# A change to a kernel

A Trainium2 kernel in raw Bass. Each change is traced through the code before it is run; then its result is given, and at the end why.

## The inputs

From the reference program:

~~~python
kernel_name = 'mk_seq_postln_d1_jaxref_r4_3b8f8a'
~~~

The reference program's inputs, by name, type and shape:

~~~text
L0_attn_hidden_states: float32 [8, 512, 512]
L0_attn_in_proj_w: float32 [2048, 512]
L0_attn_conv_w: float32 [1024, 4]
L0_attn_conv_b: float32 [1024]
L0_attn_x_proj_w: float32 [64, 1024]
L0_attn_dt_proj_w: float32 [1024, 32]
L0_attn_dt_proj_b: float32 [1024]
L0_attn_A_log: float32 [1024, 16]
L0_attn_D: float32 [1024]
L0_attn_out_proj_w: float32 [512, 1024]
L0_ffn_gate_w: float32 [8, 512]
L0_ffn_expert_w: float32 [8, 512, 512]
L0_ffn_expert_b: float32 [8, 512]
~~~

## The kernel

This version passes the check below. Parts that the changes do not touch are left out, as marked.

~~~python
from contextlib import ExitStack
import concourse.bass as bass
from concourse import mybir
ALU = mybir.AluOpType
ACT = mybir.ActivationFunctionType
F32 = mybir.dt.float32
U32 = mybir.dt.uint32
I32 = mybir.dt.int32
AX = mybir.AxisListType
P = 128
NB = 8
L = 512
DM = 512
DI = 2 * DM
NS = 16
RANK = DM // 16
TAPS = 4
NE = 8
TOP = 2
KD = DM // P
ND = DI // P
NT = L // P
KX = RANK + 2 * NS
HALF = DI // DM
EPS = 1e-5
TILES = (TOP * L + NE * (P - 1)) // P
FORI = 3
USES_BANK = ("z", "yT", "out", "x1T", "gate", "count", "rank", "wT", "bias", "xsT", "moe", "x", "xproj", "Ct", "yinit", "dt")
QUARTERS = ND // 2
STEPS = NS * QUARTERS
NH = HALF * NT
BANKS = 3
Z_SLOTS = 4
def each(name, n):
    return [(name, j) for j in range(n)]
def by_half(name):
    return [(name, h, t) for h in range(HALF) for t in range(NT)]
EPI = [("load_res",)] + by_half("out") + by_half("yT") + by_half("z") + [("ln1",), ("ln1x",)] + each("x1T", NT) \
    + [("gate",), ("count",), ("rank",), ("place",)] + each("scatter", NT) + [("load_E",), ("route",), ("wT",)] + each("xsT", TILES) \
    + each("bias", NT) + each("moe", TILES) + each("gather", NT) + each("combine", NT) + [("ln2",), ("ln2x",), ("store",)]
PRO = [("load_hx",)] + each("x", ND) + each("sig", ND) + [("load_hz",)] + each("xproj", 2) + [("Ct",)] + each("skip", ND) + each("yinit", ND) + each("dt", ND)
def needs(x):
    name, k = x[0], x[-1] if len(x) == 2 else 0
    i = x[1] * NT + x[2] if len(x) == 3 else None
    def half(name, i):
        return (name, i // NT, i % NT)
    if name == "z":
        return [(half("yT", i - Z_SLOTS), 0), (half("z", i - 1), 2 if i == NT else 0)]
    if name == "yT":
        return [(half("z", i), 3), (half("out", i - 4), 0)]
    if name == "out":
        return [(half("yT", i), 2), (half("out", i - 1), 2 if i == NT else 0)]
    return {
        "ln1": [(half("out", HALF * NT - 1), 1)], "ln1x": [(("ln1",), 3)], "x1T": [(("ln1x",), 1 + (k > 1))], "gate": [(("x1T", NT - 1), 2)],
        "count": [(("gate",), 3)], "rank": [(("count",), 0)], "place": [(("rank",), 1)], "scatter": [(("place",), 2 + (k == NT - 1))],
        "load_E": [(("place",), 1)], "route": [(("place",), 1)], "wT": [(("route",), 1)],
        "bias": [(("wT",), 2), (("scatter", NT - 1), 3), (("bias", k - 1), 3)] if name == "bias" else [],
        "xsT": [(("scatter", NT - 1), 3), (("xsT", k - 2), 2), (("moe", k - 4), 0)] if name == "xsT" else [],
        "moe": [(("xsT", k), 2), (("moe", k - 2), 2)] if name == "moe" else [],
        "gather": [(("moe", TILES - 1), 4)], "combine": [(("gather", NT - 1), 3 + k // 2)], "ln2": [(("combine", NT - 1), 0)],
        "ln2x": [(("ln2",), 2)], "store": [(("ln2x",), 0)],
        "load_hx": [(half("z", HALF * NT - 1), 0)], "load_hz_e": [(half("z", HALF * NT - 1), 0)],
        "x": [(("load_hx",), 3), (("x", k - 1), 1), (("x", k - 2), 3)] if name == "x" else [],
        "sig": [(("x", k), 4)], "load_hz": [(("x", ND - 1), 0)], "xproj": [(("sig", ND - 1), 4)], "Ct": [(("xproj", 1), 2)],
        "yinit": [(("skip", k), 2)] if name == "yinit" else [],
        "skip": [(("sig", ND - 2 + k), 5) if k < 2 else (("yinit", k - 2), 1)] if name == "skip" else [],
        "dt": [(("xproj", 1), 2), (("yinit", ND - 1), 1), (("dt", k - 1), 1), (("dt", k - 2), 3)] if name == "dt" else [],
    }.get(name, [])
SHARES = {"z": 4, "x": 4, "out": 4, "moe": 4, "xproj": 4}
COST = {"yT": 0.5, "x1T": 0.5, "xsT": 0.5, "yinit": 0.5, "gate": 0.4, "count": 0.1, "rank": 0.2, "Ct": 0.1}
ROOM = 4.2
LAG = {
    "act": {"sig": 0, "skip": 0, "gate": 2, "ln1": 2},
    "dve": {"x": 2, "z": 2, "ln1": 0, "ln1x": 0, "place": 0, "route": 0, "combine": 0, "ln2": 0, "ln2x": 0},
    "pool": {"sig": 2, "scatter": 0, "gather": 0, "dt": 4},
}
DEFAULT_LAG = {"sp": 0, "act": 1, "dve": 1, "pool": 1}
def plan(pieces):
    shares, through, waiting, over, at = [], {}, list(pieces), 0.0, 0
    while waiting:
        room, row = ROOM + min(over, 0.0), []
        ready = True
        while ready and room > 0:
            ready = [x for x in waiting if all(p not in pieces or (p in through and through[p] + d <= at) for p, d in needs(x))][:1]
            for x in ready:
                started = sum(1 for r in shares + [row] for y, _ in r if y == x)
                for share in range(started, SHARES.get(x[0], 1)):
                    if room <= 0:
                        break
                    if x[0] in USES_BANK:
                        row.append((x, share))
                        room -= COST.get(x[0], 1.0)
                else:
                    waiting.remove(x)
                    through[x] = at
                    continue
                waiting.remove(x)
                waiting.insert(0, x)
        over = room
        shares.append(row)
        at += 1
    return shares, through
class Segment:
    def __init__(self, pieces, blocks, next_blocks, steps=STEPS):
        self.shares, self.through = plan(pieces)
        self.steps = steps
        self.use = {x: k for k, x in enumerate(x for row in self.shares for x, share in row if share == 0)}
        self.blocks = blocks
        self.place = {x: (s, k) for s in range(2) for k, x in enumerate(blocks[s])}
        self.after = {x: (blocks[s] + next_blocks[s:s + 1])[k + 1:k + 2] for x, (s, k) in self.place.items()}
    def parts(self, engine):
        rows = [[] for _ in range(self.steps or 1)]
        if engine == "pe":
            parts = [(at, x) for at, row in enumerate(self.shares) for x in row]
        else:
            parts = sorted(((at + LAG.get(engine, {}).get(x[0], DEFAULT_LAG[engine]), x) for x, at in self.through.items()), key=lambda p: p[0])
        for at, x in parts:
            rows[min(len(rows) - 1, at)].append(x)
        return rows
def slots(*parts):
    return [sum([p[s] for p in parts], []) for s in range(2)]
W_ZO = [[("Wz", 0), ("Wz", 1)], [("Wo", 0), ("Wo", 1)]]
W_X = [[("Wx", 0)], [("Wx", 1)]]
W_E = [[("We", k) for k in range(1, TILES, 2)], [("We", k) for k in range(0, TILES, 2)]]
FIRST_X, FIRST_ZO = [("Wx", 0), ("Wx", 1)], [("Wz", 0), ("Wo", 0)]
LATE = each("skip", ND) + each("yinit", ND) + each("dt", ND)
FULL = EPI[:EPI.index(("xsT", 0))] + PRO[:PRO.index(LATE[0])] + EPI[EPI.index(("xsT", 0)):] + LATE
SEG_FIRST = Segment([x for x in PRO if x != ("load_hz",)], W_X, FIRST_X, 0)
SEG_PRO = Segment(PRO, W_X, FIRST_ZO)
SEG_FULL = Segment(FULL, slots(W_ZO, W_X, W_E), FIRST_ZO)
SEG_EPI = Segment(EPI + [("load_hz_e",)], slots(W_ZO, W_E), FIRST_ZO)
SEG_LAST = Segment(EPI, slots(W_ZO, W_E), [], 0)
PRO_USES, EPI_USES = len(SEG_PRO.use) // BANKS, len(SEG_EPI.use) // BANKS
PRO_W, EPI_W = [len(x) for x in SEG_PRO.blocks], [len(x) for x in SEG_EPI.blocks]
assert len(SEG_PRO.use) == BANKS * PRO_USES and len(SEG_EPI.use) == BANKS * EPI_USES
def block_of(piece):
    name = piece[0]
    if name == "z":
        return ("Wz", piece[1]), piece[2] == NT - 1
    if name == "out":
        return ("Wo", piece[1]), piece[2] == NT - 1
    if name == "moe":
        return ("We", piece[1]), True
    if name == "x":
        return ("Wx", piece[1] // KD), piece[1] % KD == KD - 1
    return None, False
LAST_READER = {block_of(x)[0]: x for x in PRO + EPI if block_of(x)[1]}
class When:
    def __init__(self, seg, b, odd, bank_base, w_base):
        self.seg, self.b, self.odd = seg, b, odd
        self.e, self.p = b - 1, b + 1
        self.bank_base, self.w_base = bank_base, w_base
    def bank(self, piece):
        k = self.seg.use[piece]
        return k % BANKS, self.bank_base + k // BANKS + 1
    def weights(self, block):
        s, k = self.seg.place[block]
        return s, self.w_base[s] + (k + 1)
def periods(engine, period, last):
    def w_base(pros, epis):
        return [pros * PRO_W[s] + epis * EPI_W[s] for s in range(2)]
# ... lines 162 to 171 left out
def build(nc, hid, hidT, w_inT, conv_w, conv_b, w_xT, w_dtT, dt_b, A_log, D, w_outT, gateT, w_expT, exp_b, ident_c, before_c, ramp_c, out):
    with ExitStack() as ctx:
        def sb(name, shape, dt=F32):
            return ctx.enter_context(nc.sbuf_tensor(name, shape, dt))
        def sem(name):
            return ctx.enter_context(nc.semaphore(name))
        def pair(name):
            return [sem(f"{name}{s}") for s in range(2)]
# ... lines 180 to 183 left out
        ident = sb("ident", [P, P])
        before = sb("before", [P, P])
# ... lines 186 to 189 left out
        dtb = sb("dtb", [P, ND])
        dskip = sb("dskip", [P, ND])
# ... lines 192 to 195 left out
        xpre = [sb(f"xpre{s}", [P, L + TAPS - 1]) for s in range(2)]
        rows = sb("rows", [KX + NE, L])
        xdbl, wTs = rows[0:KX, :], rows[KX:KX + NE, :]
        side = [sb(f"side{s}", [P, L]) for s in range(2)]
# ... lines 200 to 204 left out
        Ct = [sb(f"Ct{s}", [P, NT, NS]) for s in range(2)]
# ... lines 206 to 218 left out
        hits = sb("hits", [P, NT, NE])
        gap = sb("gap", [P, NT])
        eg = sb("eg", [P, NT])
        den = sb("den", [P, NT])
        mix = sb("mix", [P, NT, TOP])
        hit_w = sb("hit_w", [P, NT, TOP, NE])
        wt = sb("wt", [P, NT, NE])
        over = sb("over", [P, NE, NT])
        tiles = sb("tiles", [P, NE])
        end = sb("end", [P, NE])
        begin = sb("begin", [P, NE])
        row = sb("row", [P, NT, NE])
        hit_row = sb("hit_row", [P, NT, TOP, NE])
        place = sb("place", [P, NT, TOP], U32)
        past = sb("past", [1, TILES, NE])
        owner = sb("owner", [1, TILES])
        tile_expert = sb("tile_expert", [1, TILES], I32)
        ysb = [sb("ysb", [P, DM])[:, :], xpre[1][:, TAPS - 1:]]
        zy = [xpre[0][:, TAPS - 1:], xpre[1][:, TAPS - 1:], zs[0][:, :], zs[1][:, :]]
        dA = [ctx.enter_context(nc.psum_tensor(f"dA{s}", [P, L], F32)) for s in range(2)]
        hTp = [ctx.enter_context(nc.psum_tensor(f"hTp{s}", [P, DM], F32)) for s in range(3)]
        bank = [ctx.enter_context(nc.psum_tensor(f"bank{s}", [P, 512], F32)) for s in range(BANKS)]
        b_dram = nc.dram_tensor("b_scratch", (NB, NS, L), F32).ap()
        xs_dram = nc.dram_tensor("sorted_tokens", (TILES * P, DM), F32).ap()
        ys_dram = nc.dram_tensor("sorted_results", (TILES * P, DM), F32).ap()
        const_in = sem("const_in")
        negA_ready = sem("negA_ready")
        pads_ready = sem("pads_ready")
        w_loaded = pair("w_loaded")
        hidT_in = sem("hidT_in")
        res_in = sem("res_in")
        bank_full = [sem(f"bank_full{s}") for s in range(BANKS)]
        bank_taken = [sem(f"bank_taken{s}") for s in range(BANKS)]
        tap_done = sem("tap_done")
        conv_done = sem("conv_done")
        sig_step = sem("sig_step")
        x_ready = sem("x_ready")
        xd_ready = sem("xd_ready")
        b_stored = sem("b_stored")
        b_loaded = pair("b_loaded")
        sp_step = sem("sp_step")
        sp_ready = sem("sp_ready")
        delta_ready = sem("delta_ready")
        u_ready = sem("u_ready")
        exp_done = sem("exp_done")
# ... lines 264 to 290 left out
        seen, seen_sp, seen_pool = sem("seen"), sem("seen_sp"), sem("seen_pool")
        def tok(t):
            return slice(t * P, (t + 1) * P)
        def block_src(block):
            kind, h = block
            cols = slice(h * DM, (h + 1) * DM)
            if kind == "Wx":
                src = w_inT[:, cols]
            elif kind == "Wz":
                src = w_inT[:, DI + h * DM:DI + (h + 1) * DM]
            elif kind == "Wo":
                src = w_outT[cols, :]
            else:
                src = w_expT[h]
            return src.rearrange("(k p) n -> p k n", p=P)
        NCONST = 12
        def tile_slot(k):
            return k % 2, k // 2 + 1, (TILES + 1 - k % 2) // 2
        def choices(t):
            return tokT[:, t, :], (zs[0][:, :], zs[1][:, :], ysb[0], xpre[0][:, TAPS - 1:])[t]
        blk = ctx.enter_context(nc.Block())
        @blk.sync
        def _(sync):
# ... lines 314 to 324 left out
            sync.wait_ge(pads_ready, 5)
            sync.dma_start(xs_dram.rearrange("(k p) c -> p k c", p=P), ysb[0].unsqueeze(1).broadcast_to((P, TILES, DM))).then_inc(xs_zeroed, 16)
            def load_B(b, n):
                sync.dma_start(Bbc[n % 2][:, :], b_dram[b, n:n + 1, :].broadcast_to((P, L))).then_inc(b_loaded[n % 2], 16)
            def load_expert(w, k):
                sync.sem_inc(seen_sp, 1)
                e = sync.value_load(tile_expert[0:1, k:k + 1], min_val=0, max_val=NE - 1)
                s = w.weights(("We", k))[0]
                sync.dma_start(wslot[s][:, :, :], block_src(("We", e))).then_inc(w_loaded[s], 16)
            def load_tokens(k):
                s = k % 2
                sync.dma_start(zs[s][:, :], xs_dram[k * P:(k + 1) * P, :]).then_inc(xs_in[s], 16)
            def piece(w, x):
# ... lines 338 to 357 left out
                elif name == "store":
                    for t in range(NT):
                        sync.wait_ge(out_ready, w.e * NT + (t + 1))
                        sync.dma_start(out[w.e, tok(t), :], res[:, t, :]).then_inc(out_stored, 16)
                elif name == "load_E":
                    sync.wait_ge(owner_ready, w.e + 1)
# ... lines 364 to 396 left out
            def period(w):
                for step, pieces in enumerate(w.seg.parts("sp")):
                    n, q = step // QUARTERS, step % QUARTERS
                    if w.seg.steps and q == 0:
                        if not (w.seg is SEG_PRO and n == 0):
                            sync.wait_ge(dbu_done, w.b * (NS * ND) + n * ND)
                        if n + 1 < NS:
                            load_B(w.b, n + 1)
                        elif w.seg is not SEG_EPI:
                            load_B(w.p, 0)
                    for x in pieces:
                        piece(w, x)
                if w.seg is SEG_FIRST:
                    sync.wait_ge(b_stored, 16)
                    load_B(w.p, 0)
# ... lines 412 to 414 left out
        def _(pe):
            def accumulate(dst, lhs, rhs, n, share=None):
                for k in range(n) if share is None else range(n * share // 4, n * (share + 1) // 4):
                    mm = nc.tensor.matmul(dst, lhs(k), rhs(k), start=(k == 0), stop=(k == n - 1))
                return mm
            def state_part(G, n, i, first):
                g, t = i // NT, i % NT
                if t == 0:
                    pe.wait_ge(scan_done, G * ND + (g + 1) * KD)
                if not (first and n == 0 and i < 3):
                    pe.wait_ge(acc_done, G * NH + (i - 2 if i >= 3 else (-1, 0, -2)[i]))
                for j in range(KD):
                    mm = nc.tensor.transpose(hTp[i % 3][:, tok(j)], hst[n % 2][:, g * KD + j, tok(t)], ident[:, :])
                mm.then_inc(hT_done, 1)
            def piece(w, x, share):
                name = x[0]
                s, v = w.bank(x)
                ps = bank[s]
                if share == 0 and not (isinstance(v, int) and v == 1):
                    pe.wait_ge(bank_taken[s], v - 1)
                block, used_up = block_of(x)
                if block:
                    slot_w, loads = w.weights(block)
                    W = wslot[slot_w]
                    if share == 0:
                        pe.wait_ge(w_loaded[slot_w], loads * 16)
                if name == "x":
                    j = x[1]
                    if j == 0 and share == 0:
                        pe.wait_ge(hidT_in, 16 if w.seg is SEG_FIRST else w.p * 32)
                    mm = accumulate(ps[:, :], lambda k: W[:, k, tok(j % KD)], lambda k: hT[:, k, :], KD, share)
                elif name == "xproj":
                    c = slice(x[1] * (L // 2), (x[1] + 1) * (L // 2))
                    if share == 0:
                        pe.wait_ge(x_ready, w.p * ND + ND)
                    mm = accumulate(ps[0:KX, c], lambda k: w_x[:, k, :], lambda k: u[1 - w.odd][:, k, c], ND, share)
                elif name == "Ct":
                    sx, vx = w.bank(("xproj", 1))
                    pe.wait_ge(bank_taken[sx], vx)
                    for t in range(NT):
                        mm = nc.tensor.matmul(ps[:, t * NS:(t + 1) * NS], xdbl[0:KX, tok(t)], ident[0:KX, RANK + NS:KX], start=True, stop=True)
                elif name == "yinit":
                    j = x[1]
                    pe.wait_ge(xd_ready, w.p * ND + (j + 1))
                    for t in range(NT):
                        mm = nc.tensor.transpose(ps[:, tok(t)], side[j % 2][:, tok(t)], ident[:, :])
                elif name == "dt":
                    j = x[1]
                    mm = nc.tensor.matmul(ps[:, :], w_dt[:, j * P:(j + 1) * P], xdbl[0:RANK, :], start=True, stop=True)
                elif name == "z":
                    t = x[2]
                    if x[1] == 0 and t == 0 and share == 0:
                        pe.wait_ge(hidT_in, 2 * NB * 16 if w.seg is SEG_LAST else w.e * 32 + 48)
                    mm = accumulate(ps[:, :], lambda k: hT[:, k, tok(t)], lambda k: W[:, k, :], KD, share)
                elif name == "yT":
                    h, t = x[1], x[2]
                    pe.wait_ge(yg_done, w.e * (HALF * NT) + (h * NT + t + 1))
                    for k in range(KD):
                        mm = nc.tensor.transpose(ps[:, tok(k)], zy[t][:, tok(k)], ident[:, :])
                elif name == "out":
                    h, t = x[1], x[2]
                    sy, vy = w.bank(("yT", h, t))
                    if share == 0:
                        pe.wait_ge(bank_taken[sy], vy)
                    mm = accumulate(ps[:, :], lambda k: tokT[:, k, tok(t)], lambda k: W[:, k, :], KD, share)
                elif name == "x1T":
                    t = x[1]
                    pe.wait_ge(x1_ready, w.e * NT + (t + 1))
                    for k in range(KD):
                        mm = nc.tensor.transpose(ps[:, tok(k)], res[:, t, tok(k)], ident[:, :])
                elif name == "gate":
                    for t in (NT - 2, NT - 1):
                        sy, vy = w.bank(("x1T", t))
                        pe.wait_ge(bank_taken[sy], vy)
                    for t in range(NT):
                        mm = accumulate(ps[:, t * NE:(t + 1) * NE], lambda k: tokT[:, k, tok(t)], lambda k: gate[:, k, :], KD)
# ... lines 491 to 494 left out
                elif name == "bias":
                    t = x[1]
                    sy, vy = w.bank(("wT",))
                    pe.wait_ge(bank_taken[sy], vy)
                    mm = nc.tensor.matmul(ps[:, :], wTs[:, tok(t)], expb, start=True, stop=True)
                elif name == "count":
# ... lines 501 to 520 left out
                if share == SHARES.get(name, 1) - 1:
                    mm.then_inc(bank_full[s], 1)
            def period(w):
                first = w.seg is SEG_PRO
                for step, pieces in enumerate(w.seg.parts("pe")):
                    n, q = step // QUARTERS, step % QUARTERS
                    m = n if q == 3 else n - 1
                    parts = (2 * ((q + 1) % QUARTERS), 2 * ((q + 1) % QUARTERS) + 1)
                    if not w.seg.steps or (first and m < 0):
                        parts = ()
                    for i in parts[:1]:
                        state_part(w.b * NS + m, m % NS, i, first)
                    for x, share in pieces:
                        piece(w, x, share)
                    for i in parts[1:]:
                        state_part(w.b * NS + m, m % NS, i, first)
            def last(w):
                for i in range(2, NH):
                    state_part(NB * NS - 1, NS - 1, i, False)
                period(w)
# ... lines 541 to 544 left out
        def _(act):
            nc.scalar.preload_act_table_set("natural_log_exp_and_others")
            act.wait_ge(const_in, 16 * NCONST)
            nc.scalar.activation(negA[:, :, :], negA[:, :, :], ACT.Exp).then_inc(negA_ready, 1)
            act.wait_ge(negA_ready, 2)
            act.wait_ge(pads_ready, 3)
            def rsqrt(w, base):
                act.wait_ge(mv_ready, w.e * (2 * NT) + (base + 1) * NT)
                nc.scalar.activation(lnv[:, :], mv[:, :, 1], ACT.Ln, bias=eps[:, 0:1]).then_inc(lnv_ready, 1)
                act.wait_ge(lnv_ready, w.e * 2 + (base + 1))
                nc.scalar.activation(rstd[:, :], lnv[:, :], ACT.Exp, scale=-0.5).then_inc(rstd_ready, 1)
            def piece(w, x):
                name = x[0]
# ... lines 558 to 561 left out
                if name == "x":
                    j = x[1]
                    if not (w.seg is SEG_FIRST and j < 2):
                        act.wait_ge(conv_done, w.p * ND + (j - 1))
                    nc.scalar.activation(u[1 - w.odd][:, j, :], ps[:, :], ACT.Identity, bias=cb[:, j:j + 1], scale=cw[:, j, TAPS - 1:TAPS])
                    nc.scalar.activation(xpre[j % 2][:, TAPS - 1:], ps[:, :], ACT.Copy).then_inc(bank_taken[s], 1)
                elif name == "sig":
                    j, base = x[1], w.p * (3 * ND) + 3 * x[1]
                    a = side[j % 2][:, :]
                    if not (w.seg is SEG_FIRST and j < 2):
                        act.wait_ge(x_ready, w.p * ND + (j - 1))
                    act.wait_ge(conv_done, w.p * ND + (j + 1))
                    nc.scalar.activation(a, u[1 - w.odd][:, j, :], ACT.Exp, scale=-1.0).then_inc(sig_step, 1)
                    act.wait_ge(sig_step, base + 1)
                    nc.scalar.activation(a, a, ACT.Ln, bias=1.0).then_inc(sig_step, 1)
                    act.wait_ge(sig_step, base + 2)
                    nc.scalar.activation(a, a, ACT.Exp, scale=-1.0).then_inc(sig_step, 1)
                elif name == "xproj":
                    c = slice(x[1] * (L // 2), (x[1] + 1) * (L // 2))
                    if not (isinstance(w.p, int) and w.p == 0):
                        act.wait_ge(b_stored, w.p * 16)
                    nc.scalar.activation(xdbl[:, c], ps[0:KX, c], ACT.Copy).then_inc(bank_taken[s], 1)
                elif name == "yinit":
                    j = x[1]
                    if w.seg is SEG_FULL:
                        act.wait_ge(yg_done, w.e * (HALF * NT) + HALF * NT)
                    nc.scalar.activation(y[1 - w.odd][:, :, j * P:(j + 1) * P], ps[:, :].rearrange("p (t d) -> p t d", t=NT),
                                         ACT.Copy).then_inc(bank_taken[s], 1)
                elif name == "skip":
                    j = x[1]
                    act.wait_ge(x_ready, w.p * ND + ND)
                    if j > 1:
                        sy, vy = w.bank(("yinit", j - 2))
                        act.wait_ge(bank_full[sy], vy)
                    nc.scalar.activation(side[j % 2][:, :], u[1 - w.odd][:, j, :], ACT.Copy, scale=dskip[:, j:j + 1]).then_inc(xd_ready, 1)
                elif name == "dt":
                    j, a = x[1], side[x[1] % 2]
                    if not (isinstance(w.p, int) and w.p == 0 and j < 2):
                        act.wait_ge(delta_ready, w.p * ND + (j - 1))
                    nc.scalar.activation(a[:, :], ps[:, :], ACT.Abs, bias=dtb[:, j:j + 1]).then_inc(sp_step, 1)
                    nc.scalar.activation(delta[1 - w.odd][:, j, :], ps[:, :], ACT.Relu, bias=dtb[:, j:j + 1]).then_inc(bank_taken[s], 1)
                    act.wait_ge(sp_step, w.p * (2 * ND) + (2 * j + 1))
                    nc.scalar.activation(a[:, :], a[:, :], ACT.Exp, scale=-1.0).then_inc(sp_step, 1)
                    act.wait_ge(sp_step, w.p * (2 * ND) + (2 * j + 2))
                    nc.scalar.activation(a[:, :], a[:, :], ACT.Ln, bias=1.0).then_inc(sp_ready, 1)
                elif name == "z":
                    i = x[1] * NT + x[2]
                    if i == 0:
                        act.wait_ge(combined, w.e * (TOP * NT) + 1)
                    if i > 1:
                        act.wait_ge(yg_done, w.e * (HALF * NT) + (i - 1))
                    base = w.e * (2 * HALF * NT) + 2 * i
                    a = side[i % 2][:, :]
                    nc.scalar.activation(zy[i % Z_SLOTS], ps[:, :], ACT.Copy)
                    nc.scalar.activation(a, ps[:, :], ACT.Exp, scale=-1.0).then_inc(bank_taken[s], 1)
                    act.wait_ge(bank_taken[s], v)
                    nc.scalar.activation(a, a, ACT.Ln, bias=1.0).then_inc(zsig_step, 1)
                    act.wait_ge(zsig_step, base + 1)
                    nc.scalar.activation(a, a, ACT.Exp, scale=-1.0).then_inc(zsig_step, 1)
                elif name in ("yT", "x1T", "xsT"):
                    t = x[-1] % NT
                    nc.scalar.activation(tokT[:, :, tok(t)], ps[:, :].rearrange("p (k t) -> p k t", k=KD), ACT.Copy).then_inc(bank_taken[s], 1)
                elif name == "ln1":
                    rsqrt(w, 0)
                elif name == "ln2":
                    rsqrt(w, 1)
                elif name == "gate":
                    act.wait_ge(gap_ready, w.e + 1)
                    nc.scalar.activation(eg[:, :], gap[:, :], ACT.Exp).then_inc(eg_ready, 1)
                elif name == "moe":
                    slot, come, tiles_in = tile_slot(x[1])
                    if come > 1:
                        act.wait_ge(ys_stored[slot], w.e * (16 * tiles_in) + 16 * (come - 1))
                    nc.scalar.activation(ysb[slot], ps[:, :], ACT.Copy).then_inc(bank_taken[s], 1)
                elif name == "wT":
                    nc.scalar.activation(wTs, ps[0:NE, :], ACT.Copy).then_inc(bank_taken[s], 1)
            def period(w):
                for step, pieces in enumerate(w.seg.parts("act")):
                    n, q = step // QUARTERS, step % QUARTERS
                    if w.seg.steps:
                        for j in (2 * q, 2 * q + 1):
                            if n == 0:
                                act.wait_ge(u_ready, w.b * ND + (j + 1))
                            if not (w.seg is SEG_PRO and n == 0 and j < 2):
                                act.wait_ge(scan_done, w.b * (NS * ND) + (n * ND + j - 1))
                            nc.scalar.activation(dA[j % 2][:, :], delta[w.odd][:, j, :], ACT.Exp, scale=negA[:, j, n:n + 1]).then_inc(exp_done, 1)
                    for x in pieces:
                        piece(w, x)
            periods(act, period, period)
        @blk.gpsimd
        def _(pool):
            def piece(w, x):
                if x[0] == "scatter":
# ... lines 655 to 658 left out
                    for c in range(TOP):
                        nc.gpsimd.indirect_dma_start(xs_dram[:, :], bass.IndirectOffsetOnAxis(ap=place[:, t, c:c + 1], axis=0),
                                                     res[:, t, :], None).then_inc(scattered, 16)
                elif x[0] == "gather":
                    t = x[1]
                    if t == 0:
                        for k in range(2):
                            slot, _, tiles_in = tile_slot(k)
                            pool.wait_ge(ys_stored[slot], w.e * (16 * tiles_in) + 16 * tiles_in)
                            pool.sem_inc(seen_pool, 1)
                    for c in range(TOP):
                        nc.gpsimd.indirect_dma_start(choices(t)[c], None, ys_dram[:, :],
                                                     bass.IndirectOffsetOnAxis(ap=place[:, t, c:c + 1], axis=0)).then_inc(gathered, 16)
                elif x[0] == "sig":
                    j, x_j = x[1], u[1 - w.odd][:, x[1], :]
                    pool.wait_ge(sig_step, w.p * (3 * ND) + 3 * (j + 1))
                    nc.gpsimd.tensor_tensor(x_j, x_j, side[j % 2][:, :], ALU.mult).then_inc(x_ready, 1)
                elif x[0] == "dt":
                    delta_of(w, x[1])
            def delta_of(w, j):
                d, x_j = delta[1 - w.odd][:, j, :], u[1 - w.odd][:, j, :]
                pool.wait_ge(sp_ready, w.p * ND + (j + 1))
                nc.gpsimd.tensor_tensor(d, d, side[j % 2][:, :], ALU.add).then_inc(delta_ready, 1)
                pool.wait_ge(delta_ready, w.p * ND + (j + 1))
                nc.gpsimd.tensor_tensor(x_j, d, x_j, ALU.mult).then_inc(u_ready, 1)
            def period(w):
                for step, pieces in enumerate(w.seg.parts("pool")):
                    n, q = step // QUARTERS, step % QUARTERS
                    if w.seg.steps:
                        if q == 0:
                            pool.wait_ge(b_loaded[n % 2], w.b * (16 * NS // 2) + 16 * (n // 2 + 1))
                        for j in (2 * q, 2 * q + 1):
                            if n == 0:
                                pool.wait_ge(u_ready, w.b * ND + (j + 1))
                            if not (w.seg is SEG_PRO and n == 0 and j < 4):
                                pool.wait_ge(scan_done, w.b * (NS * ND) + (n * ND + j - 3))
                            nc.gpsimd.tensor_tensor(dbu[j % 4][:, :], u[w.odd][:, j, :], Bbc[n % 2][:, :], ALU.mult).then_inc(dbu_done, 1)
                    for x in pieces:
                        piece(w, x)
            pool.wait_ge(xs_zeroed, 16)
            periods(pool, period, period)
        @blk.vector
        def _(dve):
            for s in range(2):
                nc.vector.memset(xpre[s][:, 0:TAPS - 1], 0.0).then_inc(pads_ready, 1)
            dve.sem_inc(combined, 1)
            nc.vector.memset(eps[:, :], EPS).then_inc(pads_ready, 1)
            nc.vector.memset(ysb[0], 0.0).then_inc(pads_ready, 1)
            nc.vector.memset(ones[:, :], 1.0).then_inc(pads_ready, 1)
            dve.wait_ge(negA_ready, 1)
            nc.vector.tensor_scalar(negA[:, :, :], negA[:, :, :], -1.0, None, ALU.mult).then_inc(negA_ready, 1)
            def state_part(G, n, i, odd, first):
                g, t = i // NT, i % NT
                y_part = y[odd][:, t, g * DM:(g + 1) * DM]
                dve.wait_ge(hT_done, G * NH + (i + 1))
                if not (first and n == 0):
                    dve.wait_ge(acc_done, G * NH + (i + 1 - NH))
                nc.vector.scalar_tensor_tensor(y_part, hTp[i % 3][:, :], Ct[odd][:, t, n:n + 1], y_part, ALU.mult, ALU.add).then_inc(acc_done, 1)
            ROUTE_STEPS = 2 * NT + 12
            def norm(w, base, t):
                dve.wait_ge(rstd_ready, w.e * 2 + (base + 1))
                return nc.vector.tensor_scalar(res[:, t, :], res[:, t, :], mv[:, t, 0:1], rstd[:, t:t + 1], ALU.subtract, ALU.mult)
            def stats(w, base, t):
                nc.vector.bn_stats(st[:, t, :], res[:, t, :]).then_inc(st_done, 1)
            def aggregate(w, base):
                for t in range(NT):
                    dve.wait_ge(st_done, w.e * (2 * NT) + (base * NT + t + 1))
                    dve.sem_inc(seen, 1)
                    nc.vector.bn_aggr(mv[:, t, :], st[:, t, :]).then_inc(mv_ready, 1)
            def piece(w, x):
# ... lines 729 to 733 left out
                if name == "x":
# ... lines 735 to 737 left out
                    for k in range(TAPS - 1):
# ... lines 739 to 741 left out
                        tap = nc.vector.scalar_tensor_tensor(x_j, xpre[j % 2][:, k:k + L], cw[:, j, k:k + 1], x_j, ALU.mult, ALU.add)
                        tap.then_inc(conv_done if k == TAPS - 2 else tap_done, 1)
                elif name == "Ct":
                    nc.vector.tensor_copy(Ct[1 - w.odd][:, :, :], ps[:, 0:NT * NS].rearrange("p (t n) -> p t n", t=NT)).then_inc(bank_taken[s], 1)
                elif name == "z":
                    h, t = x[1], x[2]
# ... lines 748 to 750 left out
                    dve.wait_ge(acc_done, w.e * (NS * NH) + ((NS - 1) * NH + h * NT + t + 1))
                    nc.vector.tensor_tensor(zy[t], zy[t], y[1 - w.odd][:, t, h * DM:(h + 1) * DM], ALU.mult).then_inc(zy_done, 1)
                    dve.wait_ge(zy_done, i + 1)
                    dve.wait_ge(zsig_step, i * 2 + 2)
                    nc.vector.tensor_tensor(zy[t], zy[t], side[t % 2][:, :], ALU.mult).then_inc(yg_done, 1)
                elif name == "out":
                    h, t = x[1], x[2]
                    if h == 0 and t == 0:
                        dve.wait_ge(res_in, w.e * 16 + 16)
                    if h:
                        so, vo = w.bank(("out", 0, t))
                        dve.wait_ge(bank_taken[so], vo)
                    nc.vector.tensor_tensor(res[:, t, :], ps[:, :], res[:, t, :], ALU.add).then_inc(bank_taken[s], 1)
                    if h:
                        dve.wait_ge(bank_taken[s], v)
# ... lines 766 to 771 left out
                elif name == "gate":
# ... lines 773 to 788 left out
                    dve.wait_ge(route_step, base + (2 * NT + 2))
                    nc.vector.tensor_tensor(hits[:, :, :], hit[:, :, 0, :], hit[:, :, 1, :], ALU.add).then_inc(hits_ready, 1)
                elif name == "place":
                    base = w.e * ROUTE_STEPS + (2 * NT + 2)
# ... lines 793 to 796 left out
                    dve.wait_ge(bank_taken[sc], vc)
                    nc.vector.tensor_reduce(tiles[:, :], over[:, :, :], AX.X, ALU.add).then_inc(route_step, 1)
                    dve.wait_ge(route_step, base + 1)
                    nc.vector.tensor_tensor_scan(end[:, :], ones[:, 0:NE], tiles[:, :], 0.0, ALU.mult, ALU.add).then_inc(route_step, 1)
                    dve.wait_ge(route_step, base + 2)
                    nc.vector.tensor_tensor(begin[:, :], end[:, :], tiles[:, :], ALU.subtract).then_inc(route_step, 1)
                    nc.vector.tensor_tensor(past[:, :, :], ramp[0:1, 0:TILES].unsqueeze(2).broadcast_to((1, TILES, NE)),
                                            end[0:1, :].unsqueeze(1).broadcast_to((1, TILES, NE)), ALU.is_ge).then_inc(route_step, 1)
                    sr, vr = w.bank(("rank",))
                    dve.wait_ge(bank_full[sr], vr)
                    dve.wait_ge(route_step, base + 3)
                    nc.vector.scalar_tensor_tensor(row[:, :, :], begin[:, :].unsqueeze(1).broadcast_to((P, NT, NE)), float(P),
                                                   bank[sr][:, 0:NT * NE].rearrange("p (t e) -> p t e", t=NT), ALU.mult, ALU.add).then_inc(bank_taken[sr], 1)
                    dve.wait_ge(route_step, base + 4)
                    nc.vector.tensor_reduce(owner[:, :], past[:, :, :], AX.X, ALU.add).then_inc(route_step, 1)
                    dve.wait_ge(bank_taken[sr], vr)
                    nc.vector.tensor_tensor(hit_row[:, :, :, :], hit[:, :, :, :], row[:, :, :].unsqueeze(2).broadcast_to((P, NT, TOP, NE)),
                                            ALU.mult).then_inc(route_step, 1)
                    dve.wait_ge(route_step, base + 5)
                    nc.vector.tensor_scalar(tile_expert[:, :], owner[:, :], float(NE - 1), None, ALU.min).then_inc(owner_ready, 1)
                    dve.wait_ge(route_step, base + 6)
                    with nc.allow_low_precision(reason="whole numbers below 2 ** 24"):
                        nc.vector.tensor_reduce(place[:, :, :], hit_row[:, :, :, :], AX.X, ALU.add).then_inc(place_ready, 1)
                elif name == "route":
                    base = w.e * ROUTE_STEPS + (2 * NT + 8)
                    dve.wait_ge(eg_ready, w.e + 1)
                    nc.vector.tensor_scalar(den[:, :], eg[:, :], 1.0, None, ALU.add).then_inc(route_step, 1)
                    dve.wait_ge(route_step, base + 1)
                    nc.vector.reciprocal(mix[:, :, 0], den[:, :]).then_inc(route_step, 1)
# ... lines 826 to 830 left out
                    dve.wait_ge(route_step, base + 4)
                    nc.vector.tensor_tensor(wt[:, :, :], hit_w[:, :, 0, :], hit_w[:, :, 1, :], ALU.add).then_inc(wt_ready, 1)
                elif name == "bias":
                    t = x[1]
                    dve.wait_ge(scattered, w.e * (16 * TOP * NT) + 16 * TOP * NT)
                    nc.vector.tensor_tensor(res[:, t, :], ps[:, :], res[:, t, :], ALU.add).then_inc(bank_taken[s], 1)
                elif name == "combine":
                    t = x[1]
# ... lines 839 to 841 left out
                    for c in range(TOP):
                        if c:
                            dve.wait_ge(combined, w.e * (TOP * NT) + (TOP * t + c + 1))
                        nc.vector.scalar_tensor_tensor(res[:, t, :], choices(t)[c], mix[:, t, c:c + 1], res[:, t, :],
                                                       ALU.mult, ALU.add).then_inc(combined, 1)
                    dve.wait_ge(combined, w.e * (TOP * NT) + (TOP * (t + 1) + 1))
                    stats(w, 1, t)
# ... lines 849 to 853 left out
            def period(w):
                first = w.seg is SEG_PRO
                for step, pieces in enumerate(w.seg.parts("dve")):
                    n, q = step // QUARTERS, step % QUARTERS
                    done = n * NH + 2 * q - (NH - 1)
                    def add_part(k):
                        if w.seg.steps and not (first and k < 0):
                            state_part(w.b * NS + k // NH, k // NH % NS, k % NH, w.odd if k >= 0 else 1 - w.odd, first)
                    add_part(done)
                    for j in (2 * q, 2 * q + 1) if w.seg.steps else ():
                        tile = n * ND + j + 1
                        dve.wait_ge(exp_done, w.b * (NS * ND) + tile)
                        dve.wait_ge(dbu_done, w.b * (NS * ND) + tile)
                        if not (first and n < 2):
                            dve.wait_ge(hT_done, w.b * (NS * NH) + ((n - 2) * NH + (j // KD + 1) * NT))
                        nc.vector.tensor_tensor_scan(hst[n % 2][:, j, :], dA[j % 2][:, :], dbu[j % 4][:, :], 0.0, ALU.mult, ALU.add).then_inc(scan_done, 1)
                    add_part(done + 1)
                    for x in pieces:
                        piece(w, x)
            def last(w):
                for i in range(1, NH):
                    state_part(NB * NS - 1, NS - 1, i, 1, False)
                period(w)
            periods(dve, period, last)
def kernel(**inputs):
# ... lines 879 to 881 left out
    def arr(name):
        return np.asarray(inputs[name])
    hid = arr("L0_attn_hidden_states")
    arrays = {
# ... lines 886 to 901 left out
        "ramp_c": np.tile(np.concatenate([np.arange(2 * NE), P * np.arange(NT)]).astype(np.float32), (P, 1)),
# ... lines 903 to 905 left out
    args = [nc.dram_tensor(f"in_{k}", v.shape, mybir.dt.from_np(v.dtype), kind="ExternalInput").ap() for k, v in arrays.items()]
    out = nc.dram_tensor("out", hid.shape, F32, kind="ExternalOutput").ap()
# ... lines 908 to 911 left out
~~~

## The check

Each version is built for the chip and then run in the instruction-level simulator with its race detector on. The run must end, and the outputs must be finite and agree with the reference within bounds. A version can fail by a data race, a semaphore race, a deadlock, NaN or inf, wrong values, a read of memory that it has not written, or a refusal by the build. The simulator fills memory that was never written with NaN and refuses most reads of bytes that still belong to an earlier tile. The race detector takes semaphore waits and drains, with what follows from them, as order. Queue order serves between TensorE's matmuls and transposes, except in the row-tile case below; on another engine it does not order a compute instruction's write after an earlier compute instruction's read, whatever the distance. It also counts as data races, when nothing orders them, two engines on one PSUM bank and 32-partition quadrant, reads included; two matmuls from different row tiles of one tiling mode into one bank and quadrant; and two Pool instructions in which different Q7 cores both read or both write the same 16 partitions, the cores being counted from each operand's start partition. A wait on an engine's compute instruction covers its earlier compute instructions. Most reads of SBUF or PSUM bytes last written under another tensor's name are refused, padding included.

## Change 1, to the kernel above

~~~diff
--- before.py
+++ after.py
@@ -68,7 +68,7 @@
     }.get(name, [])
 SHARES = {"z": 4, "x": 4, "out": 4, "moe": 4, "xproj": 4}
 COST = {"yT": 0.5, "x1T": 0.5, "xsT": 0.5, "yinit": 0.5, "gate": 0.4, "count": 0.1, "rank": 0.2, "Ct": 0.1}
-ROOM = 4.2
+ROOM = 4.8
 LAG = {
     "act": {"sig": 0, "skip": 0, "gate": 2, "ln1": 2},
     "dve": {"x": 2, "z": 2, "ln1": 0, "ln1x": 0, "place": 0, "route": 0, "combine": 0, "ln2": 0, "ln2x": 0},
~~~

### Trace

1. The single hunk alters `ROOM` from 4.2 to 4.8. It changes no buffer, shape or wait formula. `plan` packs more PE shares into a row, so the rows, the order in `seg.use` (and with it bank `k % 3` and the wait values), and the engine steps given by `LAG` all move.

2. The totals are checked first. Lengths of `use` depend only on the piece lists, so the asserts on `BANKS` hold. TILES = (1024+1016)//128 = 15. FULL costs about 196 units, which fits in 64 steps at either rate.

3. Can a bank wait now cross the step structure? The order per step has to be known.
- PE step (n,q) issues `parts[:1]`, then the pieces, then `parts[1:]`. For q<3 these are state parts 2q+2 and 2q+3 of m = n-1.
- DVE begins a step with `add_part(done)`, where done = 8n+2q-7, and reaches its pieces after it.
- So DVE step s+1 needs the second state part of PE step s, which stands behind all pieces of PE step s.
- ACT step s+1 waits only for scans of DVE step s, so ACT-drained banks can be freed while PE is inside step s.

A piece drained by DVE with lag 1 (`out`, `bias`, `Ct`, `gate`) must therefore not have its third successor in `use` start in the step where it finishes.

4. `plan` is run on FULL at 4.8, for the first trips.
- Step 0: z0 and one share of z1, room -0.2. Step 1: z1, half of z2. Step 2: rest of z2, three shares of z3. Step 3: z3 done, yT0. Step 4: yT1.
- Step 5: out0, yT2, one share of z4. Step 6: z4, half of out1. Step 7: out1, half of out2. Step 8: out2, yT3, three shares of z5.
- Step 9: z5, yT4, three shares of z6. Step 10: z6, out3. Step 11: z7, load_hx.

out0 is followed by yT2, z4, out1; out1 starts in step 6, after out0 ended in 5. out1 ends in 7, and its third successor z5 starts in 8. Both are legal.

5. Middle trips.
- Step 12: out4, yT5. 13: yT6. 14: out5, yT7, one share of x0. 15: x0, half of out6. 16: out6, half of out7. 17: out7, three shares of x1. 18: x1, ln1.
- x2 ends at 19, x3 at 21 (with ln1x), x4 at 22, x5 at 24, x6 at 25, x7 at 27.
- x1T falls in 22 and 23, gate in 25, count and rank in 28, place in 29, wT in 31, scatter 3 in 32, sig 7 in 31.

Does count's bank, held until `place`, block step 28? Only count and rank use banks there, and the next use is wT in 31. That closes.

Does moe's `ysb[1]`, an alias of `xpre[1]`, meet the convolution? x7's taps run at DVE step 29, while moe comes from 38 on. No overlap in this plan.

6. Around xproj.
- Step 35, room 4.8: xproj needs sig 7 + 4 = 35. xproj0 takes 4, leaving 0.8; xproj1 takes one share, leaving -0.2.
- Step 36, room 4.6: xproj1's three shares leave 1.6. xsT0 and xsT1 (scatter 3 + 3 = 35) leave 0.6. bias0 leaves -0.4.
- Step 37: nothing is ready, since Ct needs 36+2, xsT2 and xsT3 need 36+2, moe0 needs xsT0+2, and bias1 needs 36+3.
- Step 38, room 4.8: Ct 0.1, xsT2 0.5, xsT3 0.5, then moe0 begins with 3.7 left and takes all four shares.

The uses in step 38 are Ct (k), xsT2, xsT3, moe0 (k+3): moe0 has Ct's bank.

7. Is that bank freed in time? PE runs `pe.wait_ge(bank_taken[s], v - 1)` at share 0 of moe0, which needs Ct's `tensor_copy(...).then_inc(bank_taken[s], 1)`. Ct has the default DVE lag 1, hence DVE step 39.
- Step 39 is n=9, q=3: done = 72+6-7 = 71, so `state_part` waits for `hT_done` at G*NH+i+1, the 72nd of the period.
- PE step 38 is n=9, q=2, m=8, parts (6,7). Part 7 of m=8 is index 71, the 72nd, issued by `for i in parts[1:]` after the pieces.

PE waits for DVE, and DVE waits for a transpose behind PE's own wait. No other increment serves either.

8. Does 4.2 meet the same row? With similar timing, xproj1 leaves about 0.4 in step 36, so only xsT0 fits; xsT1 goes to 37 and xsT3 to 39. Step 38 then holds Ct, xsT2, moe0 and goes below zero, so no third successor begins. The change creates the cycle.

9. The left-out `periods` and parts of `piece` are unseen, but the printed waits form the cycle in the FULL segment on every timing. The forecast is a deadlock between PE and DVE over Ct's bank at step 38; no earlier certain fault was found.

Verdict before the run: it deadlocks (chance of passing: 6 in 100).

### Result

The version deadlocked.

~~~text
DeadlockException: Deadlock detected!
simulate(): machine quiescent with 8 timeline(s) still parked — deadlock:
  Core 0: PE waits for ACT, ACT waits for PE.
  The program has branches, so an instruction said to be still to come may never run.
  Core 0: PE is stuck at I-20429 (FusedRegOps, just before kernel.py:418): bank_taken1 (Sem111) is 33 and must be >= 34. ACT I-8705 (Activation, kernel.py:616) adds 1 on each pass of its loop, and ACT is stuck in that loop at I-9322; 105 more instructions would add to it.
  Core 0: ACT is stuck at I-9322 (Activation, kernel.py:635): bank_full1 (Sem108) is 34 and must be >= 35. PE I-2876 (Matmult, kernel.py:418) adds 1 on each pass of its loop, and PE is stuck in that loop at I-20429; 105 more instructions would add to it.
  Core 0: SP is stuck at I-325 (EventSemaphore, just before kernel.py:331): bank_full1 (Sem108) is 34 and must be >= 35. PE I-2876 (Matmult, kernel.py:418) adds 1 on each pass of its loop, and PE is stuck in that loop at I-20429; 105 more instructions would add to it.
  Core 0: PL is stuck at I-12291 (TensorTensor, kernel.py:695): scan_done (Sem127) is 206 and must be >= 207. DVE I-14625 (TensorScalarPtr, kernel.py:869) adds 1 on each pass of its loop, and DVE is stuck in that loop at I-16033; 383 more instructions would add to it.
  Core 0: DVE is stuck at I-16033 (EventSemaphore, just before kernel.py:716): hT_done (Sem128) is 199 and must be >= 200. P
~~~

## Trying a fix

Step 7 found it: PE's `bank_taken1` 34 is Ct's release, which moe0 needs; ACT and SP want moe0's `bank_full1` 35; DVE's `hT_done` 200 is 128 + 72, at step 39. Draining Ct at DVE lag 0, step 38, frees the bank without that transpose.

~~~diff
--- before.py
+++ after.py
@@ -72,5 +72,5 @@
 LAG = {
     "act": {"sig": 0, "skip": 0, "gate": 2, "ln1": 2},
-    "dve": {"x": 2, "z": 2, "ln1": 0, "ln1x": 0, "place": 0, "route": 0, "combine": 0, "ln2": 0, "ln2x": 0},
+    "dve": {"x": 2, "z": 2, "Ct": 0, "ln1": 0, "ln1x": 0, "place": 0, "route": 0, "combine": 0, "ln2": 0, "ln2x": 0},
     "pool": {"sig": 2, "scatter": 0, "gather": 0, "dt": 4},
 }
~~~

DVE step 38 needs only state parts 69 and 70, and PE issues 70 before its pieces, so Ct is copied before moe0's wait. The plan stays as it is. Recounting FULL and EPI at 4.8 finds every `out` and `bias` finished a step before its third successor starts. The left-out lines of `piece` and `periods`, and a race in the unrun later steps, are the remaining risk; it is small. Chance of passing: 87 in 100.

The patched version passed the check.

The run confirms that Ct at DVE lag 0 ends the cycle and that no other fault shows in the simulator; the patched version was not run on a chip. The patch cures the fault with `ROOM` still at 4.8. It gives up Ct's one-step slack: DVE now waits for Ct's matmuls within PE's own step. `plan` still has no guard for `out` and `bias`, whose lag 1 relies on the present packing.

## Why change 1 failed

PE must not wait, before `for i in parts[1:]`, for a release that DVE makes in a later step. This rule comes from the code's own waits. Only the packing at 4.2 kept Ct's third successor out of Ct's row before the change; `plan` has no guard for it. A chip would hang too: the Trainium skill's page "Debugging Trainium Hangs" lists unsatisfiable semaphore waits as a cause.

The trace in hindsight. The forecast of a deadlock was right, and step 7 decided it.

Two steps are false. Step 6 says of step 37 "nothing is ready". skip0 needs sig6 + 5 = 29 + 5 = 34 and runs then, so yinit0 is ready from 36 and takes a use in 37. That use moves Ct from k=45 to 46 and moe0 from 48 to 49, hence bank 1 in the message. The distance of three is unchanged, so the cause stands.

Step 8 rested on a guess, "With similar timing", and its rows are false. At 4.2 sig7 falls in 32, so xsT0, xsT1 and bias0 run in 35, xproj1 ends in 37, moe0 begins in 38, and Ct comes after it in 39. Ct's third successor, xsT5, starts in 40, so the conclusion that 4.2 has no such cycle at Ct holds.

The first result settles that the unseen `periods` did not remove the cycle. The patched version's pass bears out that the lag of Ct's copy closed it, since the patch leaves the plan's rows as they were.

To carry over. When a change repacks a static schedule over rotating PSUM banks, rerun the planner and check that no row starts a bank's next user while the release of its previous user waits on work that the same engine issues later in that row.
